# A change to a kernel

A Trainium2 kernel in raw Bass. Each change is traced through the code before it is run; then its result is given, and at the end why.

## The inputs

From the reference program:

~~~python
kernel_name = 'mk_lm_tower_d1_tok_ids512_r4_286baa'
~~~

The reference program's inputs, by name, type and shape:

~~~text
x: int32 [16, 1024]
L0_tok_emb_table: float32 [3750, 128]
L0_tok_W_e2h: float32 [128, 128]
L0_tok_b_e2h: float32 [128]
L0_tok_conv_w: float32 [6, 256, 128, 3]
L0_tok_conv_b: float32 [6, 256]
L0_tok_W_h2e: float32 [128, 128]
L0_tok_b_h2e: float32 [128]
L0_attn_Wq1: float32 [128, 128]
L0_attn_Wk1: float32 [128, 128]
L0_attn_Wq2: float32 [128, 128]
L0_attn_Wk2: float32 [128, 128]
L0_attn_Wv: float32 [128, 128]
L0_attn_Wo: float32 [128, 128]
L0_attn_gw1: float32 [8, 32]
L0_attn_gb1: float32 [32]
L0_attn_gw2: float32 [32, 16]
L0_attn_gb2: float32 [16]
L0_attn_gw3: float32 [16, 1]
L0_attn_gb3: float32 [1]
L0_ffn_ln_g: float32 [128]
L0_ffn_ln_b: float32 [128]
L0_ffn_attn_w: float32 [128, 128]
L0_ffn_attn_b: float32 [128]
L0_ffn_gate_w: float32 [8, 128]
L0_ffn_fc1_w: float32 [8, 512, 128]
L0_ffn_fc1_b: float32 [8, 512]
L0_ffn_fc2_w: float32 [8, 128, 512]
L0_ffn_fc2_b: float32 [8, 128]
L0_ffn_next_w: float32 [128, 128]
L0_ffn_next_b: float32 [128]
~~~

## The kernel

This version passes the check below. Parts that the changes do not touch are left out, as marked.

~~~python
from contextlib import ExitStack
import numpy as np
import concourse.bass as bass
from concourse import mybir
F32 = mybir.dt.float32
BF16 = mybir.dt.bfloat16
I32 = mybir.dt.int32
ALU = mybir.AluOpType
ACT = mybir.ActivationFunctionType
AX = mybir.AxisListType.X
P = 128
L = 1024
T = L // P
H = 8
HD = P // H
VW = HD + 1
U = 2 * H
STEPS = U * T
E = 8
FC = 4
WS = 4
NW = P // WS
LAYERS, TAPS = 6, 3
RING = 4
SLOTS_S = 4
NPART = 6
KSC = NPART * HD
KST = KSC + 3
RUNS = ((0, 3), (3, 2), (5, 1))
LOADS = 2 * len(RUNS)
LAG_T = T + 4
LAG_V = LAG_T + 2
CH = 256
NC = L // CH
RES = 0.7071067811865476
EPS = 1e-5
QC = L // 4
def two(kind):
    return [(kind, 0), (kind, 1)]
CONV = [("conv" + half, l, c) for l in range(LAYERS) for c in range(NC) for half in "ag"]
QK = [[("qk", a, w, k) for w in range(2) for k in range(2)] for a in range(2)]
PRE = [("gather",)] + two("embT") + two("e2h") + CONV + two("h2e") + [("ln1",)] + two("xnT") + QK[0] + two("v")
POST = ([("snap",), ("std",), ("win",), ("hid1",), ("hid2",), ("logit",), ("alpha",)] + two("attT")
# ... lines 44 to 46 left out
ENGINES = {
# ... lines 48 to 56 left out
FIRST = {"convg": ("pe", "act", "dve"), "qk": ("pe", "act", "dve")}
READER = {k: ("dve" if "dve" in v else "act") for k, v in ENGINES.items() if "pe" in v and len(v) > 1}
COST = {"win": 5, "hid1": 9, "hid2": 9, "logit": 8, "alpha": 3, "attT": 4, "wo": 9, "nT": 4,
        "attw": 7, "fc1": 9, "fc2": 18, "fc2p": 9, "next": 9, "embT": 4, "e2h": 9, "conva": 13, "convg": 13, "h2e": 9, "xnT": 4,
        "qk": 9, "v": 9}
POOL_COST = {"msplit": 8, "unit": 5, "qk": 35, "convg": 23, "gather": 85, "snap": 80, "alpha": 46, "hcopy": 20,
             "ln1": 66, "ln2": 66, "ln3": 50, "gelu2": 24, "vcopy": 15}
STEP_WEIGHT = 27
GAP = {("std",): 5, ("win",): 2, ("hid1",): 2, ("hid2",): 2, ("logit",): 2, ("alpha",): 2, ("attT", 0): 4,
# ... lines 66 to 68 left out
SPREAD = {"attw": 2, "fc1": 2}
SLOTS = {"ln1": (2, 3, 4), "ln2s": (0, 1, 2, 3, 4, 6, 7), "ln3": (0, 1, 2, 3), "alpha": (0, 1, 2, 3, 4),
         "gelu2": (0, 1, 2, 3, 4), "snap": (0, 1), "hcopy": (0, 1, 2, 3, 4)}
def plan():
# ... lines 73 to 76 left out
    for n, task in {0: ("gather",), 2: ("vcopy", 0), 3: QK[1][0], 5: QK[1][1], 8: QK[1][2], 10: QK[1][3],
                    14: ("vcopy", 1)}.items():
        at[n].append(task)
    post, pre = [list(POST), T + LAG_V % T + 2], [list(PRE[1:]), T - 2]
# ... lines 81 to 83 left out
    for n in range(STEPS):
        behind = max(behind - STEP_WEIGHT, 0) + sum(POOL_COST.get(t[0], 0) for t in at[n])
        for stage in (post, pre, post):
            tasks, first = stage
            while tasks and first <= n and n % T in SLOTS.get(tasks[0][0], range(T)):
# ... lines 89 to 95 left out
                if task[0] in ("conva", "convg") and behind > STEP_WEIGHT:
                    break
                if stage is pre and any(t[0] in ("gelu1", "gelu2", "std") for t in at[n]):
                    break
                at[n].append(tasks.pop(0))
                behind += POOL_COST.get(task[0], 0)
                if task == ("wo", 1):
                    at[n].append(("hcopy",))
                first = n + (GAP.get(tasks[0], SPREAD.get(tasks[0][0], 1)) if tasks else 0)
            stage[1] = first
    assert not post[0] and not pre[0], (post, pre)
    for j in range(1, U + 1):
        at[j * T - 2].append(("msplit", j))
    for n in range(STEPS):
        at[n].sort(key=lambda task: task[0] != "unit")
    return at
BODY_TASKS = [("mrow", j) for j in range(U)] + [("unit", j) for j in range(U)] + QK[1] + POST + PRE
STEP = plan()
BODY = [task for n in range(STEPS) for task in STEP[n]]
TAIL = [("mrow", 0), ("unit", 0), ("unit", 1)] + POST
PHASES = {"pre": PRE, "body": BODY, "tail": TAIL}
def engines(phase, kind):
    return FIRST.get(kind, ENGINES[kind]) if phase == "pre" else ENGINES[kind]
class Side:
    def __init__(self, sems):
        self.sems = sems
    def upto(self, phase, i, eng, task):
        tasks = PHASES[phase]
        n = 0 if task is None else tasks.index(task) + 1
        count = sum(eng in engines(phase, t[0]) for t in tasks[:n])
        if phase == "pre":
            return count
        count += sum(eng in engines("pre", t[0]) for t in PRE)
        return i * sum(eng in ENGINES[t[0]] for t in BODY) + count
def tower_kernel(nc, ids, table, consts, w_e2h, b_e2h, conv_w, conv_b, w_h2e, b_h2e, wq1, wk1, wq2, wk2, wv, wo,
                 gw1, gb1, gw2, gb2, gw3, gb3, ln_g, ln_b, attn_w, attn_b, fc1_w, fc1_b, fc2_w, fc2_b,
                 next_w, next_b, out):
    NB = ids.shape[0] - 1
    with ExitStack() as ctx:
        def sb(name, shape, dt=F32):
            return ctx.enter_context(nc.sbuf_tensor(name, shape, dt))
        def sem(name):
            return ctx.enter_context(nc.semaphore(name))
        ps_s = ctx.enter_context(nc.psum_tensor("ps_s", [P, 2, L], F32))
        ps_t = ctx.enter_context(nc.psum_tensor("ps_t", [P, 2, 512], F32))
        ps_o = ctx.enter_context(nc.psum_tensor("ps_o", [P, 512], F32))
        ps_w = ctx.enter_context(nc.psum_tensor("ps_w", [P, 512], F32))
        cst = sb("cst", [P, P + NW + P])
# ... lines 144 to 210 left out
        s_st = sem("s_st")
        s_exp = sem("s_exp")
# ... lines 213 to 216 left out
        s_emb = sem("s_emb")
        s_exw = sem("s_exw")
        s_out = sem("s_out")
        s_dchain = sem("s_dchain")
        s_pchain = sem("s_pchain")
        side_sem = {e: sem("side_" + e) for e in ("pe", "act", "dve", "pool")}
        side = Side(side_sem)
        def wait_side(eng, phase, i, of, task=None):
            eng.wait_ge(side_sem[of], side.upto(phase, i, of, task))
        def bank_of(phase, task):
            task = ("fc2", 1) if task[0] == "fc2p" else task
            users = [t for t in PHASES[phase] if t[0] in READER]
            if phase == "body" or task not in users:
                return ps_w[:, :]
            return (ps_w[:, :], ps_t[:, 0, :], ps_t[:, 1, :])[users.index(task) % 3]
        def bank_t(phase, n):
            if phase == "tail" and n % 2:
                return ps_s[:, 0, :].rearrange("p (c q) -> p c q", c=2)
            return ps_t[:, :, :]
        def wait_bank(eng, phase, i, task):
            task = ("fc2", 1) if task[0] == "fc2p" else task
            users = [t for t in PHASES[phase] if t[0] in READER]
            at = users.index(task) - (1 if phase == "body" else 3)
            if at >= 0:
                wait_side(eng, phase, i, READER[users[at][0]], users[at])
            elif phase != "pre":
                wait_side(eng, phase, i, "act")
                wait_side(eng, phase, i, "dve")
        def wait_own(eng, phase, i, name, task):
            tasks = PHASES[phase]
            before = [t for t in tasks[:tasks.index(task)] if name in engines(phase, t[0])]
            if before or phase != "pre":
                wait_side(eng, phase, i, name, before[-1] if before else None)
        weight_loads = [(cst[:, :], consts), (we2h[:, :], w_e2h), (cw[:, :, :, :], conv_w), (cb[:, :], conv_b),
                        (wh2e[:, :], w_h2e), (wqk[:, 0, 0, :], wq1), (wqk[:, 0, 1, :], wk1), (wqk[:, 1, 0, :], wq2),
# ... lines 252 to 260 left out
        N_LOADS = len(weight_loads) + len(gate_loads)
        block = ctx.enter_context(nc.Block())
        @block.sync
        def _(sp):
            def settle():
                sp.nop(nofuse=True)
            def load_ids(b):
                sp.dma_start(idx[:, :], ids[b]).then_inc(s_idx, 16)
            def load_q(u):
                a, h, r = u // H, u % H, u % RING
                for c, (g, count) in enumerate(RUNS):
                    src = part[HD * h:HD * h + HD, a, 0, c, :]
                    sp.dma_start(qst[HD * g:HD * (g + count), r, :],
                                 src.unsqueeze(1).to_broadcast([HD, count, L])).then_inc(s_ring[r], 16)
            def load_k(u):
                a, h, r = u // H, u % H, u % RING
                for g, count in RUNS:
                    sp.dma_start(kst[HD * g:HD * (g + count), r, :], part[HD * h:HD * h + HD, a, 1, 0:count, :])\
                      .then_inc(s_ring[r], 16)
            def store_mrow(phase, i, j):
                wait_side(sp, phase, i, "dve", ("mrow", j))
                settle()
                for b in range(4):
                    sp.dma_start(qst[KSC:KST, (j - 1) % RING, :].rearrange("c (t b q) -> c t b q", t=T, b=4)[:, :, b, :],
                                 mrow[32 * b:32 * b + 3 * T, :]).then_inc(s_mrow, 16)
            def load_expert(phase, i, e):
                wait_side(sp, phase, i, "pe")
                settle()
                wait_side(sp, phase, i, "act")
                settle()
                for dst, src in ((fc1s[:, :], fc1_w[e]), (fc2s[:, :, :], fc2_w[e]), (fc1bs[:, :], fc1_b[e]),
                                 (fc2bs[:, :], fc2_b[e])):
                    sp.dma_start(dst, src).then_inc(s_exw, 16)
            def store_out(phase, i):
                wait_side(sp, phase, i, "pool", ("gelu2",))
                settle()
                sp.dma_start(out[i], z[:, :, :]).then_inc(s_out, 16)
            load_ids(0)
            for dst, src in weight_loads:
                sp.dma_start(dst, src).then_inc(s_load, 16)
            wait_side(sp, "pre", 0, "dve", QK[0][1])
            load_q(0)
            wait_side(sp, "pre", 0, "dve", QK[0][3])
            load_k(0)
            with sp.Fori(0, NB // E) as group:
                for e in range(E):
                    i = group * E + e
                    sp.wait_ge(s_emb, i * (16 * T) + 16 * T)
                    settle()
                    load_ids(i + 1)
                    load_expert("body", i, e)
                    for j in range(U):
                        if j:
                            sp.wait_ge(s_st, i * STEPS + T * (j - 3) + T + LAG_T)
                        else:
                            sp.wait_ge(s_exp, i * STEPS + 1)
                        settle()
                        store_mrow("body", i, j)
                        for part_of, load in ((1, load_q), (3, load_k)):
                            if j + 1 in (U // 2, U):
                                wait_side(sp, "body", i, "pool", QK[(j + 1) % U // H][part_of])
                                settle()
                            load((j + 1) % U)
                        if ("gelu2",) in sum((STEP[n] for n in range(j * T, j * T + T)), []):
                            store_out("body", i)
            load_expert("tail", NB, 0)
            store_mrow("tail", NB, 0)
            store_out("tail", NB)
            sp.wait_ge(s_out, 16 * (NB + 2))
        @block.tensor
        def _(pe):
            def mm(dst, lhs, rhs, start=True, stop=True, **kw):
                return nc.tensor.matmul(dst, lhs, rhs, start=start, stop=stop, **kw)
            def scores(i, n):
                u, t = n // T, n % T
                if t == 0:
                    pe.wait_ge(s_ring[u % RING], i * (4 * LOADS * 16) + LOADS * 16 * (u // RING + 1))
                pe.wait_ge(s_max, i * STEPS + n + 1)
                for c in range(2):
                    last = mm(ps_s[:, n % 2, 512 * c:512 * c + 512], qst[0:KSC, u % RING, P * t:P * t + P],
                              kst[0:KSC, u % RING, 512 * c:512 * c + 512])
                last.then_inc(s_scores, 1)
            def scores_t(i, n, phase="body"):
                m = (n - LAG_T) % STEPS
                u, t = m // T, m % T
                if t == 0:
                    pe.wait_ge(s_mrow, i * (U * 64) + 64 * (n // T + 2))
                if phase == "tail" and n:
                    pe.wait_ge(s_max, i * STEPS + 2)
                    pe.wait_ge(s_exp, i * STEPS + n)
                else:
                    pe.wait_ge(s_exp, i * STEPS + n + 1)
                bank = bank_t(phase, n)
                for c in range(2):
                    last = mm(bank[:, c, :], kst[:, u % RING, P * t:P * t + P],
                              qst[:, u % RING, 512 * c:512 * c + 512])
                last.then_inc(s_st, 1)
            def weighted(i, n, count=True, phase="body"):
                m = (n - LAG_V) % STEPS
                h, t = m // T % H, m % T
                if count:
                    pe.wait_ge(s_exp, i * STEPS + max(n, 1))
                    if t == 0:
                        wait_side(pe, phase, i, "dve", ("unit", n // T))
                    if m == 0:
                        wait_side(pe, "body", i, "pool", ("vcopy", 0))
                    if m == 6 * T:
                        wait_side(pe, "body", i, "pool", ("vcopy", 1))
                blocks = exps[:, (n - 2) % RING, :].rearrange("p (t q c) -> p q t c", t=T, q=4)
                for q in range(4):
                    last = mm(ps_o[32 * q:32 * q + 32, 0:QC], v_cur[:, t, VW * h:VW * h + 32],
                              blocks[:, q], start=(t == 0), stop=(t == T - 1))
                if count:
                    last.then_inc(s_pv, 1)
            def turn(bank, src, k):
                for q in range(4):
                    last = nc.tensor.transpose(bank[:, P * q:P * q + P], src[:, 4 * k + q, :], ident)
                return last
            def task(phase, i, tk):
                kind = tk[0]
                if "pe" not in ENGINES[kind]:
                    return
                wait_bank(pe, phase, i, tk)
                bank = bank_of(phase, tk)
                w = lambda of, t: wait_side(pe, phase, i, of, t)
                if kind == "win":
                    w("act", ("std",))
                    for t in range(T):
                        last = mm(bank[0:H * 8, NW * t:NW * t + NW], gin[:, t, :, :].rearrange("p h f -> p (h f)"),
                                  win_mean)
# ... lines 391 to 394 left out
                elif kind == "hid2":
                    pe.nop(nofuse=True)
                    w("act", ("hid1",))
                    for g in range(2):
# ... lines 399 to 449 left out
                elif kind == "embT":
                    pe.wait_ge(s_emb, (16 * T) if phase == "pre" else (i + 2) * (16 * T))
                    last = turn(bank, emb, tk[1])
                elif kind == "e2h":
# ... lines 454 to 484 left out
                last.then_inc(side_sem["pe"], 1)
            pe.wait_ge(s_load, 16 * N_LOADS)
            pe.wait_ge(s_init, 3)
            for n in range(-((-LAG_V) % T), 0):
                weighted(0, n, count=False)
            for tk in PRE:
                task("pre", 0, tk)
            wait_side(pe, "body", 0, "act")
            wait_side(pe, "body", 0, "dve")
            with pe.Fori(0, NB // E) as group:
                for e in range(E):
                    i = group * E + e
                    for n in range(STEPS):
                        scores(i, n)
                        weighted(i, n)
                        scores_t(i, n)
                        for tk in STEP[n]:
                            task("body", i, tk)
            for n in range(LAG_V):
                if n < LAG_T:
                    scores_t(NB, n, phase="tail")
                weighted(NB, n, phase="tail")
            for tk in TAIL:
                task("tail", NB, tk)
        @block.scalar
        def _(act):
            def squares(i, n):
                r, t = n // T % RING, n % T
                if t == 0:
                    wait_side(act, "body", i, "pool", ("unit", n // T - 2) if n // T > 1 else None)
                act.wait_ge(s_max, i * STEPS + n + 3)
                act.wait_ge(s_sq, i * STEPS + n + SLOTS_S - 1)
                nc.scalar.activation(junk[:, n % 2, :], neg_s[:, n % SLOTS_S, :], ACT.Exp, scale=-1.0,
                                     bias=negmax[:, r, t:t + 1],
                                     accum_out=sumsq[:, r, t:t + 1]).then_inc(s_sq, 1)
            def exp_t(i, n, phase="body"):
                act.wait_ge(s_pv, i * STEPS + n + 1)
                act.wait_ge(s_st, i * STEPS + n + 1)
                nc.scalar.activation(exps[:, n % RING, :], bank_t(phase, n).rearrange("p c q -> p (c q)"), ACT.Exp,
                                     scale=0.5).then_inc(s_exp, 1)
            def ident_act(dst, src, **kw):
                return nc.scalar.activation(dst, src, ACT.Identity, **kw)
            def copy(dst, src):
                return nc.scalar.activation(dst, src, ACT.Copy)
            def task(phase, i, tk):
                kind = tk[0]
                if "act" not in ENGINES[kind]:
                    return
                bank = bank_of(phase, tk)
                w = lambda of, t: wait_side(act, phase, i, of, t)
                if "pe" in ENGINES[kind]:
                    w("pe", tk)
                if kind == "snap":
                    w("pool", ("unit", 1))
                    last = nc.scalar.activation(gtmp[:, 0, :], dif_all[:, :, :].rearrange("p u t -> p (u t)"),
                                                ACT.Exp, scale=0.5)
                elif kind == "std":
                    w("pool", ("snap",))
                    for a in range(2):
                        last = nc.scalar.activation(
# ... lines 545 to 598 left out
                elif kind == "qk":
                    _, a, which, k = tk
                    at = QK[a].index(tk)
                    if at >= 2:
                        w(FIRST["qk"][2] if phase == "pre" else "pool", QK[a][at - 2])
                    elif phase == "body":
                        w("pool", None)
                    last = ident_act(stage[:, k, :], bank[:, :], scale=0.5 if which == 0 else 1.0)
                last.then_inc(side_sem["act"], 1)
            act.wait_ge(s_init, 1)
# ... lines 609 to 612 left out
            nc.scalar.activation(g3h[:, :], g3b[:, :], ACT.Copy, scale=0.5)
            nc.scalar.activation(cb_half[:, :], cb[:, :], ACT.Copy, scale=0.5).then_inc(s_init, 1)
            act.wait_ge(s_init, 4)
            act.sem_inc(s_sq, SLOTS_S)
            act.sem_inc(s_exp, 1)
            act.sem_inc(s_mrow, 64)
            for tk in PRE:
                task("pre", 0, tk)
            wait_side(act, "body", 0, "dve")
            with act.Fori(0, NB // E) as group:
                for e in range(E):
                    i = group * E + e
                    for n in range(STEPS):
                        exp_t(i, n)
                        for tk in STEP[n]:
                            if tk != ("fc2", 0):
                                task("body", i, tk)
                        squares(i, n)
                        if ("fc2", 0) in STEP[n]:
                            task("body", i, ("fc2", 0))
            for n in range(LAG_T):
                exp_t(NB, n, phase="tail")
            for tk in TAIL:
                task("tail", NB, tk)
        @block.vector
        def _(dve):
            pos = {"n": 0, "base": 0}
            def chain(i, ins):
                pos["n"] += 1
                ins.then_inc(s_dchain, 1)
                dve.wait_ge(s_dchain, i * pos["per"] + pos["base"] + pos["n"] if pos["loop"] else pos["base"] + pos["n"])
            def row_max(i, n):
                r, t = n // T % RING, n % T
                if t == 0:
                    wait_side(dve, "body", i, "pool", ("unit", n // T - 2) if n // T > 1 else None)
                dve.wait_ge(s_scores, i * STEPS + n + 1)
                dve.wait_ge(s_sq, i * STEPS + n + 1)
                nc.vector.tensor_scalar(neg_s[:, n % SLOTS_S, :], ps_s[:, n % 2, :], -1.0, None, ALU.mult, ALU.min,
                                        accum_out=negmax[:, r, t:t + 1]).then_inc(s_max, 1)
            def row_min(i, n):
                m = (n - 1) % STEPS
                r, t = m // T % RING, m % T
                dve.wait_ge(s_max, i * STEPS + n + 2)
                nc.vector.tensor_reduce(rowmin[:, r, t:t + 1], neg_s[:, m % SLOTS_S, :], axis=AX, op=ALU.max,
                                        negate=True).then_inc(s_min, 1)
            def collect(phase, i, j):
                if j == 2:
                    wait_side(dve, phase, i, "pool", ("snap",))
                dve.wait_ge(s_pv, i * STEPS + T * j + LAG_V % T + 2)
                return nc.vector.transpose(o_raw[:, (j - 2) % U, :], ps_o[:, 0:QC])
            def moments(i, src, k, tiles=range(T)):
                for t in tiles:
                    last = nc.vector.bn_stats(bn[:, t, :], src[:, t, :])
                chain(i, last)
                dve.nop(nofuse=True)
                for t in tiles:
                    last = nc.vector.bn_aggr(mv[:, k, t, :], bn[:, t, :])
                return last
            def first(tk):
                wait_side(dve, "pre", 0, "act", tk)
                if tk[0] == "convg":
                    _, l, c = tk
                    x_in = xc[:, l % 2, 1 + CH * c:1 + CH * c + CH]
# ... lines 676 to 679 left out
                    return nc.vector.tensor_scalar(x_out, ctmp[:, 2, :], RES, 1.0, ALU.mult, ALU.mult)
                _, a, which, k = tk
                dst = part[:, a, which, :, 512 * k:512 * k + 512]
                chain(0, nc.vector.tensor_copy(dst[:, 0, :], stage[:, k, :]))
                chain(0, nc.vector.tensor_tensor(srest, stage[:, k, :], dst[:, 0, :], ALU.subtract))
                chain(0, nc.vector.tensor_copy(dst[:, 1, :], srest))
                return nc.vector.tensor_tensor(dst[:, 2, :], srest, dst[:, 1, :], ALU.subtract)
            def task(phase, i, tk):
                kind = tk[0]
                if "dve" not in engines(phase, kind):
                    return
                if phase == "pre" and kind in FIRST:
                    wait_own(dve, phase, i, "dve", tk)
                    first(tk).then_inc(side_sem["dve"], 1)
                    return
                bank = bank_of(phase, tk)
                w = lambda of, t: wait_side(dve, phase, i, of, t)
                if "pe" in ENGINES[kind]:
                    w("pe", tk)
                four = bank[:, :].rearrange("p (q c) -> p q c", q=4)
                if kind == "mrow":
                    j = tk[1]
                    w("pool", ("msplit", j) if j else None)
                    dve.wait_ge(s_mrow, i * (U * 64) + 64 * (j + 1))
                    last = nc.vector.transpose(mrow[:, :], mparts[:, :, :].rearrange("p c t -> p (c t)"))
                elif kind == "unit":
                    wait_own(dve, phase, i, "dve", tk)
                    last = collect(phase, i, tk[1])
                elif kind == "snap":
                    w("pool", None)
                    wait_own(dve, phase, i, "dve", tk)
                    last = nc.vector.reciprocal(recip[:, :, :], o_units[:, :, :, HD])
                elif kind == "win":
                    last = nc.vector.tensor_copy(winm[:, :], bank[0:H * 8, 0:T * NW])
                elif kind == "alpha":
                    last = nc.vector.tensor_copy(alpha_q[:, :], bank[:, 0:T * H])
                elif kind == "wo":
                    k = 4 * tk[1]
                    if k == 0:
                        w("pool", None)
                    last = nc.vector.tensor_tensor(h2[:, k:k + 4, :], four, h_cur[:, k:k + 4, :], ALU.add)
                elif kind == "ln2s":
                    w("dve", ("wo", tk[1] // 2))
                    last = moments(i, h2, 0, range(2 * tk[1], 2 * tk[1] + 2))
                elif kind == "next":
                    k = 4 * tk[1]
                    if k == 0:
                        dve.wait_ge(s_out, i * 16 + 16)
                    last = nc.vector.tensor_tensor(z[:, k:k + 4, :], four,
                                                   row[:, 1, :].unsqueeze(1).to_broadcast([P, 4, P]), ALU.add)
                elif kind == "h2e":
                    k = 4 * tk[1]
                    if k == 0 and phase == "body":
                        w("pool", ("hcopy",))
                    last = nc.vector.tensor_tensor(h_next[:, k:k + 4, :], four,
                                                   row[:, 0, :].unsqueeze(1).to_broadcast([P, 4, P]), ALU.add)
                elif kind == "ln1":
                    w("dve", ("h2e", 1))
                    last = moments(i, h_next, 2)
                elif kind == "v":
                    k = 4 * tk[1]
                    if k == 0 and phase == "body":
                        w("pool", ("vcopy", 1))
                    last = nc.vector.tensor_copy(
                        v_next[:, k:k + 4, :].rearrange("p q (h c) -> p q h c", h=H)[:, :, :, 0:HD],
                        four.rearrange("p q (h c) -> p q h c", h=H))
                last.then_inc(side_sem["dve"], 1)
            for t in (g1, g2, g3):
                last = nc.vector.memset(t[:].rearrange("p a b -> p (a b)") if len(t.shape) == 3 else t[:, :], 0.0)
            last.then_inc(s_init, 1)
            for t in (negmax, rowmin, sumsq):
                nc.vector.memset(t[:, :, :], 0.0)
            for t in (recip, mean_all, sq_all, dif_all):
                nc.vector.memset(t[:, :, :], 0.0)
            nc.vector.memset(exps[:, :, :], 1.0)
            nc.vector.memset(neg_s[:, :, :], 0.0)
            nc.vector.memset(qst[:, :, :], 0.0)
            nc.vector.memset(kst[:, :, :], 0.0)
            nc.vector.memset(rs_pow[:, :], -0.5)
            nc.vector.memset(xc[:, :, 0:1], 0.0)
            last = nc.vector.memset(xc[:, :, L + 1:L + 2], 0.0)
            pos.update(loop=False, base=0, per=0)
            chain(0, last)
            last = nc.vector.memset(kst[KSC:KST, :, :], 1.0)
            last.then_inc(s_init, 1)
            dve.sem_inc(s_out, 16)
            dve.sem_inc(s_max, 2)
            dve.wait_ge(s_load, 16 * N_LOADS)
            dve.wait_ge(s_init, 4)
            for tk in PRE:
                task("pre", 0, tk)
            pos.update(loop=True, base=pos["n"], n=0, per=5)
            with dve.Fori(0, NB // E) as group:
                for e in range(E):
                    i = group * E + e
                    pos.update(n=0)
                    for n in range(STEPS):
                        row_max(i, n)
                        for tk in STEP[n]:
                            if tk[0] == "unit":
                                task("body", i, tk)
                        row_min(i, n)
                        for tk in STEP[n]:
                            if tk[0] != "unit":
                                task("body", i, tk)
            assert pos["n"] == pos["per"], pos
            row_min(NB, 0)
            pos.update(n=0)
            for tk in TAIL:
                task("tail", NB, tk)
        @block.gpsimd
        def _(pool):
            pos = {"n": 0, "base": 0, "loop": False, "per": 0}
            def chain(i, ins):
                pos["n"] += 1
                ins.then_inc(s_pchain, 1)
                pool.wait_ge(s_pchain, i * pos["per"] + pos["base"] + pos["n"] if pos["loop"]
                             else pos["base"] + pos["n"])
            tt = nc.gpsimd.tensor_tensor
            def ts(*args):
                pool.nop(nofuse=True)
                return nc.gpsimd.tensor_scalar(*args)
            def copy(dst, src):
                return ts(dst, src, 1.0, 1.0, ALU.mult, ALU.mult)
            def statistics(phase, i, j):
                u = (j - 2) % U
                r = u % RING
                pool.wait_ge(s_sq, i * STEPS + max(T * (j - 1), 0) + SLOTS_S)
                pool.wait_ge(s_min, i * STEPS + max(T * (j - 1), 0) + 1)
                if j == 2:
                    wait_side(pool, phase, i, "act", ("snap",))
                tt(dif_all[:, u, :], rowmin[:, r, :], negmax[:, r, :], ALU.add)
                return copy(sq_all[:, u, :], sumsq[:, r, :])
            def normalise(i, dst, src, k):
                chain(i, ts(rstd[:, k, :], mv[:, k, :, 1], 1.0, EPS, ALU.mult, ALU.add))
                chain(i, tt(rstd[:, k, :], rstd[:, k, :], rs_pow[:, :], ALU.pow))
                chain(i, tt(dst[:, :, :], src[:, :, :], mv[:, k, :, 0].unsqueeze(2).to_broadcast([P, T, P]),
                            ALU.subtract))
                return tt(dst[:, :, :], dst[:, :, :], rstd[:, k, :].unsqueeze(2).to_broadcast([P, T, P]), ALU.mult)
            def task(phase, i, tk):
                kind = tk[0]
                w = lambda of, t: wait_side(pool, phase, i, of, t)
                if kind == "gather":
                    b = 0 if phase == "pre" else i + 1
                    pool.wait_ge(s_idx, 16 if phase == "pre" else i * 16 + 32)
                    w("pe", None)
                    pool.nop(nofuse=True)
                    for t in range(T):
                        nc.gpsimd.indirect_dma_start(out=emb[:, t, :], out_offset=None, in_=table[:, :],
                                                     in_offset=bass.IndirectOffsetOnAxis(ap=idx[:, t:t + 1], axis=0))\
                            .then_inc(s_emb, 16)
                    return
                if "pool" not in engines(phase, kind):
                    return
                wait_own(pool, phase, i, "pool", tk)
                if kind == "unit":
                    last = statistics(phase, i, tk[1])
                elif kind == "msplit":
                    j = tk[1]
                    r = (j - 1) % RING
# ... lines 840 to 861 left out
                    def feature(f, fn):
                        for a in range(2):
                            last = fn(gin[:, :, :, 4 * a + f].rearrange("p t h -> p h t"), a)
                        return last
                    def of(src, a):
                        return src[:, H * a:H * a + H, :]
                    def of2(k, a):
                        return gtmp[:, k, U * T // 2 * a:U * T // 2 * (a + 1)].rearrange("p (h t) -> p h t", h=H)
# ... lines 870 to 928 left out
                last.then_inc(side_sem["pool"], 1)
            task("pre", 0, PRE[0])
            for t in (v_next, v_cur, h_cur):
                nc.gpsimd.memset(t[:, :, :], 0.0)
# ... lines 933 to 936 left out
            for t in (v_next, v_cur):
                last = nc.gpsimd.memset(t[:, :, 0:H * VW].rearrange("p t (h c) -> p t h c", c=VW)[:, :, :, HD:VW],
                                        1.0)
            last.then_inc(s_init, 1)
            pool.sem_inc(s_pv, 2)
            pool.wait_ge(s_init, 4)
            for tk in PRE[1:]:
                task("pre", 0, tk)
            wait_side(pool, "body", 0, "dve")
            per = 0
            for tk in BODY:
                per += {"msplit": 3, "snap": 5, "alpha": 1, "ln2": 3, "ln3": 4, "convg": 3, "ln1": 3, "qk": 3}.get(tk[0], 0)
            pos.update(loop=True, base=pos["n"], n=0, per=per)
            with pool.Fori(0, NB // E) as group:
                for e in range(E):
                    i = group * E + e
                    pos.update(n=0)
                    for n in range(STEPS):
                        for tk in STEP[n]:
                            task("body", i, tk)
            assert pos["n"] == pos["per"], pos
            pos.update(n=0)
            for tk in TAIL:
                task("tail", NB, tk)
def _constants():
    c = np.zeros((P, P + NW + P), np.float32)
    c[:, 0:P] = np.eye(P)
    for q in range(P):
        c[q, P + q // WS] = 1.0 / WS
        c[q // WS, P + NW + q] = 1.0
    return c
def kernel(**inputs):
    import concourse.bacc as _bacc
    from concourse.bass_utils import run_bass_kernel_spmd as _run
    a = {k: np.asarray(v) for k, v in inputs.items()}
    nb = a["x"].shape[0]
# ... lines 973 to 975 left out
    before = [(e - 1) % E for e in range(E)]
# ... lines 977 to 996 left out
    for name, v in arrays.items():
        v = np.ascontiguousarray(v)
        feed[f"in_{name}"] = v
        args[name] = nc.dram_tensor(f"in_{name}", v.shape, mybir.dt.from_np(v.dtype), kind="ExternalInput").ap()
    store = nc.dram_tensor("out_dram", (nb + 1, T, P, P), F32, kind="ExternalOutput").ap()
# ... lines 1002 to 1005 left out
~~~

## The check

Each version is built for the chip and then run in the instruction-level simulator with its race detector on. The run must end, and the outputs must be finite and agree with the reference within bounds. A version can fail by a data race, a semaphore race, a deadlock, NaN or inf, wrong values, a read of memory that it has not written, or a refusal by the build. The simulator fills memory that was never written with NaN and refuses most reads of bytes that still belong to an earlier tile. The race detector takes semaphore waits and drains, with what follows from them, as order. Queue order serves between TensorE's matmuls and transposes, except in the row-tile case below; on another engine it does not order a compute instruction's write after an earlier compute instruction's read, whatever the distance. It also counts as data races, when nothing orders them, two engines on one PSUM bank and 32-partition quadrant, reads included; two matmuls from different row tiles of one tiling mode into one bank and quadrant; and two Pool instructions in which different Q7 cores both read or both write the same 16 partitions, the cores being counted from each operand's start partition. A wait on an engine's compute instruction covers its earlier compute instructions. Most reads of SBUF or PSUM bytes last written under another tensor's name are refused, padding included.

## Change 1, to the kernel above

~~~diff
--- before.py
+++ after.py
@@ -17,6 +17,7 @@
 U = 2 * H
 STEPS = U * T
 E = 8
+BATCHES = 2 * E
 FC = 4
 WS = 4
 NW = P // WS
@@ -114,23 +115,27 @@
 BODY = [task for n in range(STEPS) for task in STEP[n]]
 TAIL = [("mrow", 0), ("unit", 0), ("unit", 1)] + POST
 PHASES = {"pre": PRE, "body": BODY, "tail": TAIL}
+def present(phase, i, task):
+    return not (phase == "body" and (i == 0 and task in POST or i == BATCHES - 1 and task in PRE))
 def engines(phase, kind):
     return FIRST.get(kind, ENGINES[kind]) if phase == "pre" else ENGINES[kind]
 class Side:
     def __init__(self, sems):
         self.sems = sems
+    def tasks_of(self, phase, i, eng, tasks):
+        return sum(eng in engines(phase, t[0]) and present(phase, i, t) for t in tasks)
     def upto(self, phase, i, eng, task):
         tasks = PHASES[phase]
         n = 0 if task is None else tasks.index(task) + 1
-        count = sum(eng in engines(phase, t[0]) for t in tasks[:n])
+        count = self.tasks_of(phase, i, eng, tasks[:n])
         if phase == "pre":
             return count
-        count += sum(eng in engines("pre", t[0]) for t in PRE)
-        return i * sum(eng in ENGINES[t[0]] for t in BODY) + count
+        return count + self.tasks_of("pre", 0, eng, PRE) + sum(self.tasks_of("body", b, eng, BODY) for b in range(i))
 def tower_kernel(nc, ids, table, consts, w_e2h, b_e2h, conv_w, conv_b, w_h2e, b_h2e, wq1, wk1, wq2, wk2, wv, wo,
                  gw1, gb1, gw2, gb2, gw3, gb3, ln_g, ln_b, attn_w, attn_b, fc1_w, fc1_b, fc2_w, fc2_b,
                  next_w, next_b, out):
     NB = ids.shape[0] - 1
+    assert NB == BATCHES
     with ExitStack() as ctx:
         def sb(name, shape, dt=F32):
             return ctx.enter_context(nc.sbuf_tensor(name, shape, dt))
@@ -235,7 +240,7 @@
             return ps_t[:, :, :]
         def wait_bank(eng, phase, i, task):
             task = ("fc2", 1) if task[0] == "fc2p" else task
-            users = [t for t in PHASES[phase] if t[0] in READER]
+            users = [t for t in PHASES[phase] if t[0] in READER and present(phase, i, t)]
             at = users.index(task) - (1 if phase == "body" else 3)
             if at >= 0:
                 wait_side(eng, phase, i, READER[users[at][0]], users[at])
@@ -302,31 +307,31 @@
             load_q(0)
             wait_side(sp, "pre", 0, "dve", QK[0][3])
             load_k(0)
-            with sp.Fori(0, NB // E) as group:
-                for e in range(E):
-                    i = group * E + e
-                    sp.wait_ge(s_emb, i * (16 * T) + 16 * T)
+            for i in range(NB):
+                sp.wait_ge(s_emb, i * (16 * T) + 16 * T)
+                settle()
+                if i + 1 < NB:
+                    load_ids(i + 1)
+                load_expert("body", i, i % E)
+                for j in range(U):
+                    if j:
+                        sp.wait_ge(s_st, i * STEPS + T * (j - 3) + T + LAG_T)
+                    else:
+                        sp.wait_ge(s_exp, i * STEPS + 1)
                     settle()
-                    load_ids(i + 1)
-                    load_expert("body", i, e)
-                    for j in range(U):
-                        if j:
-                            sp.wait_ge(s_st, i * STEPS + T * (j - 3) + T + LAG_T)
-                        else:
-                            sp.wait_ge(s_exp, i * STEPS + 1)
-                        settle()
-                        store_mrow("body", i, j)
-                        for part_of, load in ((1, load_q), (3, load_k)):
-                            if j + 1 in (U // 2, U):
-                                wait_side(sp, "body", i, "pool", QK[(j + 1) % U // H][part_of])
-                                settle()
+                    store_mrow("body", i, j)
+                    for part_of, load in ((1, load_q), (3, load_k)):
+                        if j + 1 in (U // 2, U):
+                            wait_side(sp, "body", i, "pool", QK[(j + 1) % U // H][part_of])
+                            settle()
+                        if i + 1 < NB or j + 1 < U:
                             load((j + 1) % U)
-                        if ("gelu2",) in sum((STEP[n] for n in range(j * T, j * T + T)), []):
-                            store_out("body", i)
+                    if i and ("gelu2",) in sum((STEP[n] for n in range(j * T, j * T + T)), []):
+                        store_out("body", i)
             load_expert("tail", NB, 0)
             store_mrow("tail", NB, 0)
             store_out("tail", NB)
-            sp.wait_ge(s_out, 16 * (NB + 2))
+            sp.wait_ge(s_out, 16 * (NB + 1))
         @block.tensor
         def _(pe):
             def mm(dst, lhs, rhs, start=True, stop=True, **kw):
@@ -378,7 +383,7 @@
                 return last
             def task(phase, i, tk):
                 kind = tk[0]
-                if "pe" not in ENGINES[kind]:
+                if "pe" not in ENGINES[kind] or not present(phase, i, tk):
                     return
                 wait_bank(pe, phase, i, tk)
                 bank = bank_of(phase, tk)
@@ -491,15 +496,13 @@
                 task("pre", 0, tk)
             wait_side(pe, "body", 0, "act")
             wait_side(pe, "body", 0, "dve")
-            with pe.Fori(0, NB // E) as group:
-                for e in range(E):
-                    i = group * E + e
-                    for n in range(STEPS):
-                        scores(i, n)
-                        weighted(i, n)
-                        scores_t(i, n)
-                        for tk in STEP[n]:
-                            task("body", i, tk)
+            for i in range(NB):
+                for n in range(STEPS):
+                    scores(i, n)
+                    weighted(i, n)
+                    scores_t(i, n)
+                    for tk in STEP[n]:
+                        task("body", i, tk)
             for n in range(LAG_V):
                 if n < LAG_T:
                     scores_t(NB, n, phase="tail")
@@ -528,7 +531,7 @@
                 return nc.scalar.activation(dst, src, ACT.Copy)
             def task(phase, i, tk):
                 kind = tk[0]
-                if "act" not in ENGINES[kind]:
+                if "act" not in ENGINES[kind] or not present(phase, i, tk):
                     return
                 bank = bank_of(phase, tk)
                 w = lambda of, t: wait_side(act, phase, i, of, t)
@@ -619,28 +622,26 @@
             for tk in PRE:
                 task("pre", 0, tk)
             wait_side(act, "body", 0, "dve")
-            with act.Fori(0, NB // E) as group:
-                for e in range(E):
-                    i = group * E + e
-                    for n in range(STEPS):
-                        exp_t(i, n)
-                        for tk in STEP[n]:
-                            if tk != ("fc2", 0):
-                                task("body", i, tk)
-                        squares(i, n)
-                        if ("fc2", 0) in STEP[n]:
-                            task("body", i, ("fc2", 0))
+            for i in range(NB):
+                for n in range(STEPS):
+                    exp_t(i, n)
+                    for tk in STEP[n]:
+                        if tk != ("fc2", 0):
+                            task("body", i, tk)
+                    squares(i, n)
+                    if ("fc2", 0) in STEP[n]:
+                        task("body", i, ("fc2", 0))
             for n in range(LAG_T):
                 exp_t(NB, n, phase="tail")
             for tk in TAIL:
                 task("tail", NB, tk)
         @block.vector
         def _(dve):
-            pos = {"n": 0, "base": 0}
+            pos = {"n": 0}
             def chain(i, ins):
                 pos["n"] += 1
                 ins.then_inc(s_dchain, 1)
-                dve.wait_ge(s_dchain, i * pos["per"] + pos["base"] + pos["n"] if pos["loop"] else pos["base"] + pos["n"])
+                dve.wait_ge(s_dchain, pos["n"])
             def row_max(i, n):
                 r, t = n // T % RING, n % T
                 if t == 0:
@@ -686,7 +687,7 @@
                 return nc.vector.tensor_tensor(dst[:, 2, :], srest, dst[:, 1, :], ALU.subtract)
             def task(phase, i, tk):
                 kind = tk[0]
-                if "dve" not in engines(phase, kind):
+                if "dve" not in engines(phase, kind) or not present(phase, i, tk):
                     return
                 if phase == "pre" and kind in FIRST:
                     wait_own(dve, phase, i, "dve", tk)
@@ -724,7 +725,7 @@
                 elif kind == "next":
                     k = 4 * tk[1]
                     if k == 0:
-                        dve.wait_ge(s_out, i * 16 + 16)
+                        dve.wait_ge(s_out, i * 16)
                     last = nc.vector.tensor_tensor(z[:, k:k + 4, :], four,
                                                    row[:, 1, :].unsqueeze(1).to_broadcast([P, 4, P]), ALU.add)
                 elif kind == "h2e":
@@ -758,7 +759,6 @@
             nc.vector.memset(rs_pow[:, :], -0.5)
             nc.vector.memset(xc[:, :, 0:1], 0.0)
             last = nc.vector.memset(xc[:, :, L + 1:L + 2], 0.0)
-            pos.update(loop=False, base=0, per=0)
             chain(0, last)
             last = nc.vector.memset(kst[KSC:KST, :, :], 1.0)
             last.then_inc(s_init, 1)
@@ -768,33 +768,26 @@
             dve.wait_ge(s_init, 4)
             for tk in PRE:
                 task("pre", 0, tk)
-            pos.update(loop=True, base=pos["n"], n=0, per=5)
-            with dve.Fori(0, NB // E) as group:
-                for e in range(E):
-                    i = group * E + e
-                    pos.update(n=0)
-                    for n in range(STEPS):
-                        row_max(i, n)
-                        for tk in STEP[n]:
-                            if tk[0] == "unit":
-                                task("body", i, tk)
-                        row_min(i, n)
-                        for tk in STEP[n]:
-                            if tk[0] != "unit":
-                                task("body", i, tk)
-            assert pos["n"] == pos["per"], pos
+            for i in range(NB):
+                for n in range(STEPS):
+                    row_max(i, n)
+                    for tk in STEP[n]:
+                        if tk[0] == "unit":
+                            task("body", i, tk)
+                    row_min(i, n)
+                    for tk in STEP[n]:
+                        if tk[0] != "unit":
+                            task("body", i, tk)
             row_min(NB, 0)
-            pos.update(n=0)
             for tk in TAIL:
                 task("tail", NB, tk)
         @block.gpsimd
         def _(pool):
-            pos = {"n": 0, "base": 0, "loop": False, "per": 0}
+            pos = {"n": 0}
             def chain(i, ins):
                 pos["n"] += 1
                 ins.then_inc(s_pchain, 1)
-                pool.wait_ge(s_pchain, i * pos["per"] + pos["base"] + pos["n"] if pos["loop"]
-                             else pos["base"] + pos["n"])
+                pool.wait_ge(s_pchain, pos["n"])
             tt = nc.gpsimd.tensor_tensor
             def ts(*args):
                 pool.nop(nofuse=True)
@@ -819,6 +812,8 @@
             def task(phase, i, tk):
                 kind = tk[0]
                 w = lambda of, t: wait_side(pool, phase, i, of, t)
+                if not present(phase, i, tk):
+                    return
                 if kind == "gather":
                     b = 0 if phase == "pre" else i + 1
                     pool.wait_ge(s_idx, 16 if phase == "pre" else i * 16 + 32)
@@ -943,19 +938,10 @@
             for tk in PRE[1:]:
                 task("pre", 0, tk)
             wait_side(pool, "body", 0, "dve")
-            per = 0
-            for tk in BODY:
-                per += {"msplit": 3, "snap": 5, "alpha": 1, "ln2": 3, "ln3": 4, "convg": 3, "ln1": 3, "qk": 3}.get(tk[0], 0)
-            pos.update(loop=True, base=pos["n"], n=0, per=per)
-            with pool.Fori(0, NB // E) as group:
-                for e in range(E):
-                    i = group * E + e
-                    pos.update(n=0)
-                    for n in range(STEPS):
-                        for tk in STEP[n]:
-                            task("body", i, tk)
-            assert pos["n"] == pos["per"], pos
-            pos.update(n=0)
+            for i in range(NB):
+                for n in range(STEPS):
+                    for tk in STEP[n]:
+                        task("body", i, tk)
             for tk in TAIL:
                 task("tail", NB, tk)
 def _constants():
~~~

### Trace

1. Hunks, in order.
 - `BATCHES = 2 * E` gives 16, and `assert NB == BATCHES` is added.
 - `present` drops POST tasks at body 0 and PRE tasks at body 15.
 - `upto` now sums the present tasks per batch instead of multiplying by i.
 - `wait_bank` filters its users by `present` (banks ps_w and ps_t).
 - SP: Fori becomes a Python loop. `load_ids` is skipped at i=15, as is the last q/k load into ring slot 0. `store_out` is skipped at i=0. The last s_out wait becomes 16*(NB+1). `load_expert("body", i, i % E)` stays for every i.
 - PE, ACT, DVE, Pool: loops unrolled, with a `present` guard in each `task`.
 - `chain` on DVE and Pool waits on a running count (s_dchain, s_pchain).
 - `next` waits for s_out at i*16.

2. Does `upto` agree with the increments? Each engine's `task` returns before its `then_inc(side_sem[...], 1)` exactly when `present` is false. The same predicate is in `tasks_of`. For i=0 the base is the PRE count. For i=1 it adds QK[1], mrow, unit, msplit, vcopy, hcopy and PRE, without POST. For i=16 (tail) it adds 16 bodies, the last without PRE. A wait naming a skipped task, such as SP's `wait_side(sp, "body", 15, "pool", QK[0][1])`, counts only the present tasks up to that position, so it asks for nothing that never comes. `wait_own` may name a skipped task as `before[-1]`, and the count is then still that of all earlier present ones. The counts agree.

3. Which tasks are outside POST and PRE? `("hcopy",)` and `("vcopy", k)` are appended by `plan` itself, and `msplit`, `mrow`, `unit` and QK[1] also stay. Body 0 therefore still moves h_next to h_cur and v_next to v_cur, which body 1's POST needs. The rest of the POST list and the copies' own bodies are partly left out, so this rests on the printed parts of `plan`.

4. `wait_bank`: at body 0 the first user is QK[1][0]. `at` is -1, so it waits for all of PRE on act and dve. Later users wait for the reader of the previous present user. In body 15 the last present users are followed by the tail, whose first three users wait for all of the body. The bank handovers hold.

5. s_idx and s_emb: `load_ids(0)` gives 16, and `load_ids(1)` in body 0 gives 32, which is what the body-0 gather waits for (i*16+32). In body 14 the gather waits for 256, given by sixteen loads (0 to 15). In body 15 both the load and the gather are gone. SP's wait in body 15 is 15*128+128 = 2048, which is the pre gather plus bodies 0 to 14 at 128 each. This closes.

6. s_out: DVE adds 16 at the start. Body 1 `next` waits for 16, met before any store. Body 2 waits for 32, met after body 1's store. Body 15 waits for 240 (16 + 14*16). The tail waits for 256 (16 + 15*16). The final wait is 272, with sixteen stores. Each wait demands every store issued before it, so z is not overwritten under a store.

7. Does leaving out[0] unwritten matter? `store_out` now writes out[1] to out[16] of the (nb+1)-row tensor. The return lines are left out. Row 0 earlier held the result of a batch that does not exist, so a returned value could hardly use it, but the slice is not visible.

8. Last q/k loads: at i=15, j=15, `load(0)` into slot 0 is skipped. The tail's `scores_t` uses m=116..127, so u=14 and 15, slots 2 and 3. `store_mrow("tail", 16, 0)` writes slot 3, and there are no tail `scores`. For s_ring[0], body 15 u=12 waits for 15*384+96*4 = 6144, which comes from the pre load (96) plus 63 further loads of 96. The dropped load is the 65th for that slot, so nothing waits for it.

9. Chains: `pos["n"]` starts at zero per engine and rises with each chained instruction emitted. No skipped task is counted, since the guard comes first. Without loops the running number equals the semaphore value. This closes.

10. Which waits went away with the skipped POST of body 0? `load_expert` is still called in body 0. It issues four DMAs into fc1s, fc2s, fc1bs and fc2bs, each with `.then_inc(s_exw, 16)`. Body 1 issues four more into the same buffers, after `wait_side(sp, ..., "pe")` and `"act"`. Does either wait imply that body 0's DMAs have landed?

11. In the old code, body 0 ran fc1 and fc2, which read those weights. They must wait on s_exw for that; the waiting lines are in the left-out parts of `task`. SP's waits for all PE and ACT work of body 0 then carried the completion over. Now fc1, fc2 and the gelu work are POST tasks, and `present("body", 0, ...)` returns false for them, so their waits are not emitted. The tasks that remain in body 0 (mrow, msplit, unit, QK[1], PRE, the copies) do not use the expert weights. SP itself never waits on s_exw in any printed line.

12. Does another wait cover it? In body 0, PE waits on s_ring and s_mrow for DMAs that SP issued later than the expert loads. SP next waits on s_exp, s_st, s_emb and the side semaphores. These show that the later q/k and mrow transfers completed. The Trainium skill states that completion is not FIFO per issuing engine, and that a later k = 1 DMA's full semaphore says nothing about an earlier k = 16 DMA's other 15 engines. It adds that two DMAs through one queue are not ordered in their writes, and that the author's only ordering is the completion semaphore. `settle()` is a sequencer nop and orders no transfer.

13. So at body 1, the DMA `fc1_w[1]` into fc1s is a write with no order after the DMA `fc1_w[0]` into fc1s. The same holds for fc2s, fc1bs and fc2bs. In time a whole batch lies between them, so the values would almost surely be right. A detector working from semaphore order still has two writes to the same bytes with nothing between.

14. Could s_exw itself race? A body-1 reader would need the sum of both batches' loads, 128, which only all eight DMAs give. The exact wait is left out. If it is i*64+64, it has a single meaning. From body 2 on, SP's wait on PE and ACT includes body 1's fc1 and fc2, so the chain is restored. Only the pair of bodies 0 and 1 is exposed.

15. Other buffers that lost a reader in body 0: o_raw, dif_all and sq_all. Their writers stay in order through `wait_own`. h_cur is written by an engine task whose waits on side counts stay.

16. Weighing: counts, banks, s_out, s_idx and s_ring all close. The one fault is the write-after-write between the body-0 and body-1 expert loads, present on every schedule. The doubt is whether the checker takes a wait on a later DMA of the same queue as covering the earlier one. A smaller doubt is the unwritten row 0. The forecast is a data race on the expert weight buffers.

Verdict before the run: it fails with a data race (chance of passing: 35 in 100).

### Result

The version passed the check.

## Why change 1 passed

A near version failed with a data race:

~~~text
PsumBankConflict: PSUM bank conflict (core 0): PE WRITE(ps_w) and the earlier DVE READ(ps_w) both use PSUM bank 7, partitions 0-31, and nothing orders them: the earlier instruction is DVE instruction #5186 and engine PE is only synchronized with DVE instructions through #5184.
Prior Instruction I-64144 : DVE TensorTensor wait:S[side_pool]>=1105 out=[dt.float32@h2_set:[[1024, 128], [1, 512]]] in=[dt.float32@ps_w_set:[[512, 128], [1, 512]], dt.float32@h_cur_set:[[1024, 128], [1, 512]]] op=AluOpType.add  update:S[side_dve]++1
[cut]
~~~

From that version to this one:

~~~diff
--- before.py
+++ after.py
@@ -241,5 +241,5 @@
         def wait_bank(eng, phase, i, task):
             task = ("fc2", 1) if task[0] == "fc2p" else task
-            users = [t for t in PHASES[phase] if t[0] in READER]
+            users = [t for t in PHASES[phase] if t[0] in READER and present(phase, i, t)]
             at = users.index(task) - (1 if phase == "body" else 3)
             if at >= 0:
~~~

`present` removes tasks unevenly. In body 15 the POST users of the shared bank `ps_w` stay, while the PRE users between them vanish. `wait_bank` must wait for the reader of the bank's previous user that really runs. The filter `if t[0] in READER and present(phase, i, t)` ensures that.

The near version lacked it. Its message pairs a PE write of ps_w with a DVE TensorTensor reading ps_w and h_cur into h2. That is the `wo` task. PE was synchronized with DVE only through #5184, short of #5186.

By elimination this is body 15. Body 0 has no `wo`, bodies 1 to 14 skip nothing, and in the tail `present` is always true. The unfiltered predecessor of the next matmul is then a skipped PRE user, since the filter changes a wait only where the predecessor is absent. `upto` counts only tasks that exist, and it counts them on that user's READER. If that reader is ACT, PE gets no wait on the later DVE read at all. The skipped user is not named by the message.

The deciding rule comes from the check text: two engines on one PSUM bank and 32-partition quadrant need an order, reads included. The Trainium skill's PSUM page calls such an overlap a hardware error. With the filter, PE waits for `wo`'s DVE count.

The trace in hindsight. Step 13 went wrong. It called the `load_expert` writes of bodies 0 and 1 a race because no task of body 0 waits on `s_exw`, and the run reported none. Step 12 had noted that PE waits on later SP transfers through `s_ring` and `s_mrow`, and that SP then waits on PE. The check text says "A wait on an engine's compute instruction covers its earlier compute instructions". That rule names compute only; that the waits on those later SP transfers closed the pair is likely but not shown by a message. Step 16 named exactly this doubt and still forecast the race.

The Trainium skill's DMA page says that completion is not FIFO per issuing engine: a later k = 1 DMA's full count says nothing about an earlier k = 16 DMA's other 15 engines. The passing version still has those two write sets, and their order on a chip is not run.

Step 4 rightly said that later users wait for the reader of the previous present user, which is what the filter does. It walked only body 0's first user and the handover to the tail, and did not walk body 15, where POST users follow skipped PRE users, though `i == BATCHES - 1 and task in PRE` showed it. Its conclusion stands thanks to the filter, though it did not ask what fails without it. The recounted sums in steps 5, 6 and 8 hold.

To carry over. When a change skips tasks in the first or last pass, check that every wait which looks up a buffer's previous user skips the same tasks, since a count taken at an absent task can name the wrong engine. Before calling a DMA pair a race, separate what the checker takes as order from what the DMA page guarantees.
